# A change to a kernel

A Trainium2 kernel in Tile for eight cores. Each change is traced through the code before it is run; then its result is given, and at the end why.

## The inputs

From the reference program:

~~~python
kernel_name = 'mk_seq_postln_d1_jaxref_r8_66d5f3'
~~~

The reference program's inputs, by name, type and shape, before any split over the cores:

~~~text
L0_attn_x: bfloat16 [2, 2048, 128]
L0_attn_ln_gamma: bfloat16 [128]
L0_attn_ln_beta: bfloat16 [128]
L0_attn_in_proj_w: bfloat16 [512, 128]
L0_attn_conv_w: bfloat16 [256, 1, 4]
L0_attn_conv_b: bfloat16 [256]
L0_attn_x_proj_w: bfloat16 [96, 256]
L0_attn_dt_proj_w: bfloat16 [256, 64]
L0_attn_dt_proj_b: bfloat16 [256]
L0_attn_A_log: bfloat16 [256, 16]
L0_attn_D: bfloat16 [256]
L0_attn_out_proj_w: bfloat16 [128, 256]
L0_ffn_Wg: bfloat16 [128, 8]
L0_ffn_bg: bfloat16 [8]
L0_ffn_W1: bfloat16 [8, 128, 512]
L0_ffn_b1: bfloat16 [8, 512]
L0_ffn_W2: bfloat16 [8, 512, 128]
L0_ffn_b2: bfloat16 [8, 128]
~~~

## The kernel

This version passes the check below.

~~~python
import numpy as np
import ml_dtypes
import concourse.bass as bass
import concourse.tile as tile
from concourse import mybir
F32 = mybir.dt.float32
BF = mybir.dt.bfloat16
HF = mybir.dt.float16
ACTF = mybir.ActivationFunctionType
ALU = mybir.AluOpType
ALL8 = [list(range(8))]
def input_shard_spec():
    return {"L0_attn_x": ("core_a", None, None)}
def _tables():
    un = np.zeros((128, 4, 2, 128))
    red = np.zeros((128, 4, 2, 128))
    for b in range(2):
        for c in range(4):
            for h in range(2):
                for a in range(16):
                    for nh in range(2):
                        src = b * 64 + c * 16 + a
                        dst = nh * 64 + b * 32 + h * 16 + a
                        un[src, c, h, dst] = 1
                        red[dst, c, h, src] = 1
    first = np.zeros((128, 512))
    sb = np.zeros((128, 2), np.float32)
    first[:, 0:128] = np.eye(128)
    first[:, 128:256] = 2 * np.eye(128)
    first[:, 256:320] = np.vstack([np.eye(64), np.eye(64)])
    first[:, 384:512] = np.eye(128)
    first[127, 384:512] -= 1
    sb[:127, 0] = 1
    sb[127, 1] = 1
    bf = ml_dtypes.bfloat16
    return first.astype(bf), sb, un.reshape(128, 1024).astype(bf), red.reshape(128, 1024).astype(bf)
def kernel(tc, ins, outs):
    nc = tc.nc
    I = {k.replace("L0_attn_", "").replace("L0_ffn_", "f_"): v for k, v in ins.items()}
    I = {k: v[tuple(slice(None) for _ in v.shape)] for k, v in I.items()}
    out = outs[0][:, :, :]
    first_np, sb_np, un_np, red_np = _tables()
    t_sb = nc.inline_tensor(sb_np, name="t_sb")
    t_first = nc.inline_tensor(first_np, name="t_first")
    t_un = nc.inline_tensor(un_np, name="t_un")
    t_red = nc.inline_tensor(red_np, name="t_red")
    t_mask = nc.inline_tensor(np.array([[0.0], [1.0], [1.0], [1.0]], np.float32), name="t_mask")
    pid = nc.sync.partition_id()
    c = pid % 4
    from contextlib import ExitStack
    with ExitStack() as st:
        W = st.enter_context(tc.tile_pool(name="w", bufs=1))
        S = st.enter_context(tc.tile_pool(name="s", bufs=1))
        R = st.enter_context(tc.tile_pool(name="r", bufs=2))
        D = st.enter_context(tc.tile_pool(name="dr", bufs=1, space=bass.MemoryType.DRAM))
        PA = st.enter_context(tc.tile_pool(name="pa", bufs=2, space=bass.MemoryType.PSUM))
        PB = st.enter_context(tc.tile_pool(name="pb", bufs=2, space=bass.MemoryType.PSUM))
        PC = st.enter_context(tc.tile_pool(name="pc", bufs=1, space=bass.MemoryType.PSUM))
        PD = st.enter_context(tc.tile_pool(name="pd", bufs=2, space=bass.MemoryType.PSUM))
        PE_ = st.enter_context(tc.tile_pool(name="pe", bufs=1, space=bass.MemoryType.PSUM))
        xt = S.tile([128, 4, 128], BF, name="xt")
        xh = S.tile([12, 128], BF, name="xh")
        tab = W.tile([128, 512], BF, name="tab")
        sbt = W.tile([128, 2], F32, name="sbt")
        w1p = W.tile([128, 8, 512], HF, name="w1p")
        pre = W.tile([128, 2], F32, name="pre")
        eps6 = W.tile([128, 1], F32, name="eps6")
        identb, id2, redA, shift = tab[:, 0:128], tab[:, 128:256], tab[:, 256:384], tab[:, 384:512]
        win = W.tile([128, 2, 2, 128], BF, name="win")
        cw = W.tile([128, 2, 4], BF, name="cw")
        vec = W.tile([128, 8], BF, name="vec")
        xpw = W.tile([96, 256], BF, name="xpw")
        dtw = W.tile([128, 2, 64], BF, name="dtw")
        opw = W.tile([128, 256], BF, name="opw")
        alog = W.tile([128, 8], BF, name="alog")
        unw = W.tile([128, 8, 128], BF, name="unw")
        redw = W.tile([128, 8, 128], BF, name="redw")
        maskt = W.tile([128, 1], F32, name="maskt")
        w1 = W.tile([128, 8, 512], BF, name="w1")
        w2 = W.tile([128, 8, 4, 128], BF, name="w2")
        b2 = W.tile([128, 8, 128], BF, name="b2")
        wg = W.tile([128, 8], BF, name="wg")
        bgt = W.tile([1, 8], BF, name="bgt")
        bgf = W.tile([1, 8], F32, name="bgf")
        wgf = W.tile([128, 8], F32, name="wgf")
        warm = W.tile([128, 512], BF, name="warm")
        identh = W.tile([128, 128], HF, name="identh")
        identf = W.tile([128, 128], F32, name="identf")
        xperm = W.tile([96, 96], BF, name="xperm")
        vecf = W.tile([128, 8], F32, name="vecf")
        ones_b = W.tile([128, 128], BF, name="ones_b")
        ones_f = W.tile([1, 128], F32, name="ones_f")
        nhalf = W.tile([128, 8], F32, name="nhalf")
        none8 = W.tile([128, 8], F32, name="none8")
        dg = W.tile([128, 8, 128], BF, name="dg")
        wz = W.tile([128, 2, 128], HF, name="wz")
        xpt = W.tile([128, 2, 96], BF, name="xpt")
        dtt = W.tile([64, 2, 128], BF, name="dtt")
        owt = W.tile([128, 2, 128], BF, name="owt")
        A = W.tile([128, 8], F32, name="A")
        st6 = S.tile([128, 5, 6], F32, name="st6")
        mv = S.tile([128, 5, 2], F32, name="mv")
        rstd = S.tile([128, 5], F32, name="rstd")
        hT = S.tile([128, 4, 131], HF, name="hT")
        uc = S.tile([128, 2, 4, 128], HF, name="uc")
        sz = S.tile([128, 2, 4, 128], BF, name="sz")
        xd = S.tile([96, 512], HF, name="xd")
        dd = S.tile([128, 4, 2, 2, 128], BF, name="dd")
        uD = S.tile([128, 2, 4, 128], BF, name="uD")
        NA = 3
        ab = [S.tile([128, 8, 514], F32, name=f"ab{i}") for i in range(NA)]
        dbb = [S.tile([128, 8, 514], BF, name=f"dbb{i}") for i in range(2)]
        hsb = [S.tile([128, 8, 514], BF, name=f"hsb{i}") for i in range(2)]
        bcb = [S.tile([128, 2, 8, 512], HF, name=f"bcb{i}") for i in range(2)]
        zt = ab[2][:, 0:2, 2:514]
        xn = bcb[1][:, 0, 0:2, :].rearrange("p j t -> p (j t)")[:, 0:640].rearrange("p (k t) -> p k t", k=5)
        wconv = bcb[1][:, 1, 0:2, :].rearrange("p h (k d) -> p h k d", k=4)
        rc = [S.tile([128, 2, 2, 128], BF, name=f"rc{k}") for k in range(4)]
        bcd = [D.tile([32, 8, 128], HF, name=f"bcd{k}") for k in range(4)]
        yr = [S.tile([128, 256], BF, name=f"yr{k}") for k in range(4)]
        ev = [S.tile([128, 8, 128], BF, name=f"ev{k}") for k in range(4)]
        x1 = S.tile([128, 4, 128], F32, name="x1")
        x1T = S.tile([128, 4, 128], HF, name="x1T")
        acc = S.tile([128, 4, 128], F32, name="acc")
        wgt = S.tile([128, 4, 8], F32, name="wgt")
        fo = S.tile([128, 4, 128], BF, name="fo")
        shared = [t[:] for t in rc + bcd + yr + ev]
        EN = mybir.EngineType
        with tc.collective(replica_groups=ALL8, shared_outs=shared, sems=16) as cc, tc.manual_schedule(
            engines={EN.Pool, EN.DVE, EN.Activation, EN.PE, EN.SP}
        ):
            sm = cc.sems
            x = I["x"]
            ap = bass.AP
            nc.scalar.dma_start(out=cw[:], in_=I["conv_w"].rearrange("(h p) o k -> p h (o k)", p=128))
            nc.scalar.dma_start(out=tab[:], in_=t_first[:, :])
            nc.scalar.dma_start(out=win[:].rearrange("p q h m -> p (q h) m"), in_=I["in_proj_w"].rearrange("(g p) m -> p g m", p=128))
            v0 = x[0, bass.ds(c * 128, 128), :]
            nc.sync.dma_start(
                out=xt[:], in_=ap(v0.tensor, v0.offset, [[128, 128], [512 * 128, 4], [1, 128]], runtime_checks=v0.runtime_checks)
            )
            vh = x[0, bass.ds(c * 128 + 509, 3), :]
            nc.sync.dma_start(
                out=xh[3:12, :], in_=ap(vh.tensor, vh.offset, [[512 * 128, 3], [128, 3], [1, 128]], runtime_checks=vh.runtime_checks)
            )
            nc.sync.dma_start(out=xh[0:3, :], in_=x[0, bass.ds((c * 128 + 2045) % 2048, 3), :])
            nc.scalar.dma_start(out=xpw[:], in_=I["x_proj_w"][:, :])
            nc.scalar.dma_start(out=dtw[:], in_=I["dt_proj_w"].rearrange("(h p) m -> p h m", p=128))
            for i, nm in enumerate(["ln_gamma", "ln_beta"]):
                nc.gpsimd.dma_start(out=vec[:, i : i + 1], in_=I[nm].unsqueeze(1))
            for i, nm in enumerate(["conv_b", "dt_proj_b", "D"]):
                nc.gpsimd.dma_start(out=vec[:, 2 + 2 * i : 4 + 2 * i], in_=I[nm].rearrange("(h p) -> p h", p=128))
            nc.sync.dma_start(out=maskt[:], in_=t_mask[bass.ds(c, 1), :].to_broadcast([128, 1]))
            nc.sync.dma_start(out=unw[:].rearrange("p a b -> p (a b)"), in_=t_un[:, :])
            for nh in range(2):
                for b in range(2):
                    va = I["A_log"][bass.ds(pid * 16, 16), nh * 8 : nh * 8 + 8]
                    nc.sync.dma_start(
                        out=alog[nh * 64 + b * 32 : nh * 64 + b * 32 + 32, :],
                        in_=ap(va.tensor, va.offset, [[128 * 16, 2], [16, 16], [1, 8]], runtime_checks=va.runtime_checks),
                    )
            nc.scalar.dma_start(out=opw[:], in_=I["out_proj_w"][:, :])
            w2v = I["f_W2"].rearrange("e (q h) d -> h e q d", h=128)
            nc.sync.dma_start(out=w1[:], in_=I["f_W1"].rearrange("e d h -> d e h"))
            nc.sync.dma_start(out=w2[:, 0:4], in_=w2v[:, 0:4])
            nc.sync.dma_start(out=redw[:].rearrange("p a b -> p (a b)"), in_=t_red[:, :])
            nc.vector.memset(warm[:], 0.0)
            scr = [PD.tile([128, 512], F32, name="pd")]
            def keep(n):
                for _ in range(n):
                    nc.tensor.matmul(scr[0][:], warm[:, 0:128], warm[:], start=True, stop=True)
            keep(10)
            nc.gpsimd.memset(nhalf[:], -0.5)
            nc.gpsimd.memset(eps6[:], 1e-6)
            nc.gpsimd.memset(none8[:], -1.0)
            nc.scalar.activation(pre[:, 0:1], warm[:, 0:1], ACTF.Sqrt)
            nc.gpsimd.tensor_copy(vecf[:], vec[:])
            nc.vector.tensor_copy(identh[:], identb)
            nc.vector.tensor_copy(xperm[:, 0:64], identb[0:96, 0:64])
            nc.vector.tensor_copy(
                xperm[:, 64:96].rearrange("p (n q j) -> p n q j", n=2, q=2),
                identb[0:96, 64:96].rearrange("p (q n j) -> p n q j", n=2, q=2),
            )
            nc.vector.memset(mv[:, 4, :], 1.0)
            nc.vector.tensor_tensor(
                out=dg[:],
                in0=identb.unsqueeze(1).to_broadcast([128, 8, 128]),
                in1=cw[:].rearrange("p h k -> p (h k)").unsqueeze(2).to_broadcast([128, 8, 128]),
                op=ALU.mult,
            )
            for h in range(2):
                ps = PA.tile([128, 4, 128], F32, name="ps")
                nc.tensor.matmul(ps[:], win[:, 0, h, :], dg[:, 4 * h : 4 * h + 4, :], start=True, stop=True)
                nc.scalar.copy(wconv[:, h], ps[:])
            pw_ = PC.tile([128, 4, 128], F32, name="py")
            for h in range(2):
                nc.tensor.matmul(pw_[:, h, :], win[:, 1, h, :], identb, start=True, stop=True)
            for k in range(4):
                nc.vector.bn_stats(st6[:, k, :], xt[:, k, :])
            nc.vector.bn_stats(st6[0:12, 4, :], xh[:])
            for k in range(4):
                nc.vector.bn_aggr(mv[:, k, :], st6[:, k, :])
            nc.vector.bn_aggr(mv[0:12, 4, :], st6[0:12, 4, :])
            nc.scalar.activation(rstd[:], mv[:, :, 1], ACTF.Sqrt, bias=eps6[:, 0:1])
            nc.vector.reciprocal(rstd[:], rstd[:])
            pe1 = PE_.tile([128, 4, 128], F32, name="pe")
            for h in range(2):
                nc.tensor.matmul(pe1[:, h, 0:96], xpw[:, h * 128 : h * 128 + 128], xperm[0:96, 0:96], start=True, stop=True)
                nc.tensor.matmul(pe1[0:64, 2 + h, :], dtw[:, h, :], identb, start=True, stop=True)
            nc.scalar.copy(xpt[:], pe1[:, 0:2, 0:96])
            nc.scalar.copy(dtt[:], pe1[0:64, 2:4, :])
            nc.scalar.activation(pre[:, 1:2], warm[:, 0:1], ACTF.Silu)
            keep(7)
            for k in range(4):
                nc.vector.tensor_scalar(xn[:, k, :], xt[:, k, :], mv[:, k, 0:1], rstd[:, k : k + 1], ALU.subtract, ALU.mult)
            nc.vector.tensor_scalar(xn[0:12, 4, :], xh[:], mv[0:12, 4, 0:1], rstd[0:12, 4:5], ALU.subtract, ALU.mult)
            ps = PD.tile([128, 4, 128], F32, name="pd")
            for k in range(4):
                nc.tensor.matmul(ps[:, k, :], xn[:, k, :], identh[:], start=True, stop=True)
            ps2 = PE_.tile([128, 512], F32, name="pe")
            nc.tensor.matmul(ps2[:, 0:12], xn[0:12, 4, :], identh[0:12, 0:12], start=True, stop=True)
            keep(4)
            nc.vector.tensor_scalar(hT[:, 0:2, 3:131], ps[:, 0:2], vecf[:, 0:1], vecf[:, 1:2], ALU.mult, ALU.add)
            nc.scalar.activation(hT[:, 2:4, 3:131], ps[:, 2:4], ACTF.Identity, bias=vecf[:, 1:2], scale=vecf[:, 0:1])
            nc.vector.tensor_scalar(
                hT[:, :, 0:3], ps2[:, 0:12].rearrange("p (k t) -> p k t", k=4), vecf[:, 0:1], vecf[:, 1:2], ALU.mult, ALU.add
            )
            nc.vector.tensor_scalar_mul(hT[:, 0, 0:3], hT[:, 0, 0:3], maskt[:, 0:1])
            nc.vector.tensor_copy(wz[:], pw_[:, 0:2, :])
            for h in range(2):
                ps = PA.tile([128, 4, 128], F32, name="ps")
                for kk in range(4):
                    nc.tensor.matmul(ps[:], wconv[:, h, kk, :], hT[:, :, kk : kk + 128], start=(kk == 0), stop=(kk == 3))
                nc.scalar.activation(uc[:, h], ps[:], ACTF.Silu, bias=vecf[:, 2 + h : 3 + h])
            pz = [PC.tile([128, 512], F32, name="py"), PE_.tile([128, 512], F32, name="pe")]
            for h in range(2):
                nc.tensor.matmul(pz[h][:], wz[:, h, :], hT[:, :, 3:131], start=True, stop=True)
            px = PD.tile([128, 512], F32, name="pd")
            for h in range(2):
                nc.tensor.matmul(px[0:96, :], xpt[:, h, :], uc[:, h], start=(h == 0), stop=(h == 1))
            nc.vector.tensor_copy(xd[0:64, :], px[0:64, :])
            nc.vector.tensor_copy(xd[64:96, :], px[64:96, :])
            n0 = n1 = 0
            for k in range(4):
                n0 = cc.remote_dma_broadcast_einops(bcd[k][:], xd[64:96, k * 128 : k * 128 + 128], remote_sem=sm[k], repeat="R n t -> S n R t")
            for h in range(2):
                ps = PA.tile([128, 4, 128], F32, name="ps")
                nc.tensor.matmul(ps[:], dtt[:, h, :], xd[0:64, :], start=True, stop=True)
                nc.scalar.activation(dd[:, :, 0, h, :], ps[:], ACTF.Softplus, bias=vecf[:, 4 + h : 5 + h])
            for h in range(2):
                nc.vector.tensor_tensor(out=dd[:, :, 1, h, :], in0=dd[:, :, 0, h, :], in1=uc[:, h], op=ALU.mult)
            for k in range(4):
                n1 = cc.remote_dma_broadcast_einops(
                    rc[k][:].rearrange("p a b d -> p (a b d)"),
                    dd[:, k].rearrange("p a b d -> p (a b d)"),
                    remote_sem=sm[4 + k],
                    rearrange="R (S a) f -> S (R a) f",
                    sizes={"a": 16},
                )
            for k in range(4):
                cc.wait_inc(sm[k], n0, acquire=[bcd[k][:]])
                cc.wait_inc(sm[4 + k], n1, acquire=[rc[k][:]])
            keep(8)
            for t in ab:
                nc.gpsimd.memset(t[:, :, 0:2], 0.0)
            for t in dbb:
                nc.gpsimd.memset(t[:, :, 0:2], 0.0)
            nc.gpsimd.memset(ones_b[:], 1.0)
            nc.gpsimd.memset(ones_f[:], 1.0)
            nc.gpsimd.memset(b2[:], 0.0)
            nc.scalar.activation(A[:], alog[:], ACTF.Exp)
            nc.vector.tensor_scalar_mul(A[:], A[:], -1.0)
            for h in range(2):
                nc.scalar.activation(zt[:, h], pz[h][:], ACTF.Tanh, scale=0.5)
            for h in range(2):
                nc.vector.tensor_scalar_mul(uD[:, h], uc[:, h], vecf[:, 6 + h : 7 + h])
            for h in range(2):
                nc.vector.scalar_tensor_tensor(
                    sz[:, h].rearrange("p k t -> p (k t)"), zt[:, h], 1.0, pz[h][:], ALU.add, ALU.mult
                )
            po_ = PD.tile([128, 4, 128], F32, name="pd")
            for h in range(2):
                nc.tensor.matmul(po_[:, h, :], opw[:, h * 128 : h * 128 + 128], identb, start=True, stop=True)
            nc.vector.tensor_scalar_mul(owt[:], po_[:, 0:2, :], 0.5)
            nc.vector.tensor_copy(identf[:], identb)
            def load_moe():
                nc.sync.dma_start(out=b2[0:1], in_=I["f_b2"].unsqueeze(0))
                nc.sync.dma_start(out=sbt[:], in_=t_sb[:, :])
                nc.sync.dma_start(out=wg[:], in_=I["f_Wg"][:, :])
                nc.sync.dma_start(out=bgt[:], in_=I["f_bg"].unsqueeze(0))
            def shift_w1(e):
                p = PA.tile([128, 512], F32, name="ps")
                nc.tensor.matmul(p[:], shift, w1[:, e, :], start=True, stop=True)
                nc.scalar.copy(w1p[0:127, e, :], p[0:127])
            def load_bc(k, q, lo=0, hi=8):
                bc = bcb[k % 2]
                for nh in range(2):
                    for b in range(2):
                        p0 = nh * 64 + b * 32
                        src = bcd[k][q * 8 + nh * 16 + lo : q * 8 + nh * 16 + hi, 4 * b : 4 * b + 4, :]
                        src = src.rearrange("n c t -> n (c t)").unsqueeze(0).to_broadcast([32, hi - lo, 512])
                        nc.sync.dma_start(out=bc[p0 : p0 + 32, q, lo:hi], in_=src)
            pdl = {}
            dut = {}
            pdu = {}
            def unperm_u(k):
                pdu[k] = PA.tile([128, 512], F32, name="ps")
                unperm_(k, 1, pdu[k])
                dut[k] = R.tile([128, 512], BF, name="du", bufs=4)
                nc.scalar.copy(dut[k][:], pdu[k][:])
            def unperm_d(k):
                pdl[k] = PB.tile([128, 512], F32, name="pb")
                unperm_(k, 0, pdl[k])
            def unperm_(k, q, pp):
                for c4 in range(4):
                    for h in range(2):
                        nc.tensor.matmul(
                            pp[:, c4 * 128 : c4 * 128 + 128], unw[:, c4 * 2 + h, :], rc[k][:, q, h, :], start=(h == 0), stop=(h == 1)
                        )
            def exp_(n):
                k, j = divmod(n, 8)
                nc.scalar.activation(ab[k % NA][:, j, 2:514], pdl[k][:], ACTF.Exp, scale=A[:, j : j + 1])
            def db(p, eng):
                k, q = divmod(p, 4)
                eng.tensor_tensor(
                    out=dbb[k % 2][:, 2 * q : 2 * q + 2, 2:514],
                    in0=dut[k][:].unsqueeze(1).to_broadcast([128, 2, 512]),
                    in1=bcb[k % 2][:, 0, 2 * q : 2 * q + 2],
                    op=ALU.mult,
                )
            def col(p):
                k, q = divmod(p, 4)
                if k:
                    nc.vector.tensor_copy(dbb[k % 2][:, 2 * q : 2 * q + 2, 1:2], hsb[(k - 1) % 2][:, 2 * q : 2 * q + 2, 513:514])
            def scan(n):
                k, j = divmod(n, 8)
                nc.vector.tensor_tensor_scan(hsb[k % 2][:, j], ab[k % NA][:, j], dbb[k % 2][:, j], 0.0, ALU.mult, ALU.add)
            def hc2(n):
                k, j = divmod(n, 8)
                nc.vector.tensor_tensor(
                    out=dbb[k % 2][:, j : j + 2, 2:514], in0=hsb[k % 2][:, j : j + 2, 2:514], in1=bcb[k % 2][:, 1, j : j + 2], op=ALU.mult
                )
            def hcs(ms):
                ms = list(ms)
                while ms:
                    if len(ms) > 1 and ms[1] == ms[0] + 1:
                        hc2(ms[0])
                        ms = ms[2:]
                    else:
                        hc(ms.pop(0), nc.vector)
            def hc(n, eng):
                k, j = divmod(n, 8)
                eng.tensor_tensor(out=dbb[k % 2][:, j, 2:514], in0=hsb[k % 2][:, j, 2:514], in1=bcb[k % 2][:, 1, j], op=ALU.mult)
            py = {}
            cnt = {}
            def red(n):
                k, j = divmod(n, 8)
                i = cnt.get(k, 0)
                cnt[k] = i + 1
                if n >= 29:
                    for h in range(2):
                        for c4 in range(4):
                            nc.tensor.matmul(
                                py[k][:, h * 128 : h * 128 + 128],
                                redw[:, c4 * 2 + h, :],
                                dbb[k % 2][:, j, 2 + c4 * 128 : 2 + c4 * 128 + 128],
                                start=False,
                                stop=(n == 31 and c4 == 3 and h == 1),
                                skip_group_check=True,
                            )
                    if n == 31:
                        ycopy(k, py[k])
                    return
                last = 7 if k < 3 else 4
                if i == 0:
                    py[k] = PC.tile([128, 512], F32, name="py")
                p = py[k]
                nc.tensor.matmul(p[:], redA, dbb[k % 2][:, j, 2:514], start=(i == 0), stop=(i == last))
                if i == last:
                    ya = R.tile([128, 512], BF, name="ya")
                    nc.scalar.copy(ya[:], p[:])
                    py[k] = ya
            def ycopy(k, p):
                ys = R.tile([128, 256], BF, name="ys")
                nc.scalar.copy(ys[:], p[:, 0:256])
                py[k] = ys
            def red2(k):
                p = PA.tile([128, 512], F32, name="ps") if k < 3 else PC.tile([128, 512], F32, name="py")
                for h in range(2):
                    for c4 in range(4):
                        nc.tensor.matmul(
                            p[:, h * 128 : h * 128 + 128],
                            redw[:, c4 * 2 + h, :],
                            py[k][:, c4 * 128 : c4 * 128 + 128],
                            start=(c4 == 0 and h == 0),
                            stop=(k < 3 and c4 == 3 and h == 1),
                            skip_group_check=True,
                        )
                if k == 3:
                    py[k] = p
                    return
                ycopy(k, p)
            def ysend(k):
                n = cc.remote_dma_broadcast_einops(yr[k][:], py[k][:], remote_sem=sm[8 + k], rearrange="R (S a) f -> S (R a) f", sizes={"a": 16})
                cc.wait_inc(sm[8 + k], n, acquire=[yr[k][:]])
            s3 = {}
            def s3a(k):
                yg = R.tile([128, 2, 128], BF, name="yg")
                nc.vector.tensor_tensor(out=yg[:], in0=yr[k][:].rearrange("p (h t) -> p h t", h=2), in1=sz[:, :, k, :], op=ALU.mult)
                s3[k] = (s3[k], yg)
            def s3a_pre(k):
                po = PE_.tile([128, 512], F32, name="pe")
                po = po[:, 0:128]
                nc.tensor.matmul(po, id2, xt[:, k, :], start=True, stop=False)
                for h in range(2):
                    nc.tensor.matmul(po, uD[:, h, k, :], owt[:, h, :], start=False, stop=False)
                s3[k] = po
            def s3a_pe(k):
                po, yg = s3[k]
                for h in range(2):
                    nc.tensor.matmul(po, yg[:, h, :], owt[:, h, :], start=False, stop=(h == 1))
                s3[k] = po
            def ln_stats(src):
                s6 = R.tile([128, 6], F32, name="s6")
                m2 = R.tile([128, 2], F32, name="m2")
                nc.vector.bn_stats(s6[:], src)
                nc.vector.bn_aggr(m2[:], s6[:])
                rs = R.tile([128, 1], F32, name="rs")
                nc.vector.tensor_scalar_add(rs[:], m2[:, 1:2], 1e-5)
                nc.gpsimd.tensor_tensor(out=rs[:], in0=rs[:], in1=nhalf[:, 0:1], op=ALU.pow)
                return m2, rs
            def s3b(k):
                s3[k] = (s3[k],) + ln_stats(s3[k])
            def s3c(k):
                po, m2, rs = s3[k]
                nc.vector.tensor_scalar(x1[:, k, :], po, m2[:, 0:1], rs[:, 0:1], ALU.subtract, ALU.mult)
            def s3c_pe(k):
                pt = PE_.tile([128, 512], F32, name="pe")[:, 0:128]
                nc.tensor.transpose(pt, x1[:, k, :], identf[:])
                x1Tf = R.tile([128, 128], F32, name="x1Tf")
                nc.scalar.activation(x1T[:, k, :], pt, ACTF.Identity, bias=sbt[:, 1:2], scale=sbt[:, 0:1])
                nc.scalar.copy(x1Tf[:], pt)
                s3[k] = x1Tf
            def s3c_lg(k):
                x1Tf = s3[k]
                pg = PE_.tile([128, 512], F32, name="pe")
                nc.tensor.matmul(pg[:, 0:8], x1Tf[:], wgf[:], start=True, stop=False)
                nc.tensor.matmul(pg[:, 0:8], ones_f[:], bgf[:], start=False, stop=True)
                s3[k] = pg
            def s3d(k):
                pg = s3[k]
                m8 = R.tile([128, 8], F32, name="m8")
                nc.vector.max(m8[:], pg[:, 0:8])
                nm = R.tile([128, 1], F32, name="nm")
                nc.vector.tensor_scalar_mul(nm[:], m8[:, 0:1], -0.5)
                th = R.tile([128, 8], F32, name="th")
                nc.scalar.activation(th[:], pg[:, 0:8], ACTF.Tanh, bias=nm[:, 0:1], scale=0.5)
                lg = R.tile([128, 8], F32, name="lg")
                nc.scalar.copy(lg[:], pg[:, 0:8])
                pg = lg
                s3[k] = (pg, m8, th)
            def s3e(k):
                pg, m8, th = s3[k]
                if k < 2:
                    t1 = R.tile([128, 8], F32, name="t1")
                    t2 = R.tile([128, 8], F32, name="t2")
                    t3 = R.tile([128, 1], F32, name="t3")
                    P = nc.gpsimd
                    P.tensor_scalar(t1[:], th[:], -1.0, 1.0, ALU.mult, ALU.add)
                    P.tensor_tensor(out=t1[:], in0=t1[:], in1=none8[:], op=ALU.pow)
                    P.tensor_scalar_add(t2[:], th[:], 1.0)
                    P.tensor_tensor(out=t2[:], in0=t2[:], in1=t1[:], op=ALU.mult)
                    P.tensor_tensor(out=t1[:, 0:4], in0=t2[:, 0:4], in1=t2[:, 4:8], op=ALU.add)
                    P.tensor_tensor(out=t1[:, 4:6], in0=t1[:, 0:2], in1=t1[:, 2:4], op=ALU.add)
                    P.tensor_tensor(out=t3[:], in0=t1[:, 4:5], in1=t1[:, 5:6], op=ALU.add)
                    P.tensor_tensor(out=t3[:], in0=t3[:], in1=none8[:, 0:1], op=ALU.pow)
                    P.tensor_scalar(t1[:], pg[:, 0:8], m8[:, 1:2], t3[:, 0:1], ALU.is_ge, ALU.mult)
                    P.tensor_tensor(out=wgt[:, k, :], in0=t1[:], in1=t2[:], op=ALU.mult)
                    return
                dn = R.tile([128, 8], F32, name="dn")
                nc.vector.tensor_scalar(dn[:], th[:], -1.0, 1.0, ALU.mult, ALU.add)
                nc.vector.reciprocal(dn[:], dn[:])
                ex = R.tile([128, 8], F32, name="ex")
                su = R.tile([128, 1], F32, name="su")
                nc.vector.scalar_tensor_tensor(ex[:], th[:], 1.0, dn[:], ALU.add, ALU.mult, accum_out=su[:])
                nc.vector.reciprocal(su[:], su[:])
                nc.vector.scalar_tensor_tensor(ex[:], pg[:, 0:8], m8[:, 1:2], ex[:], ALU.is_ge, ALU.mult)
                nc.vector.tensor_scalar_mul(wgt[:, k, :], ex[:], su[:, 0:1])
            gts = {}
            pos = {}
            def moe1(k, e):
                ph = PA.tile([128, 4, 128], F32, name="ps")
                for q in range(4):
                    nc.tensor.matmul(ph[:, q, :], w1p[:, e, q * 128 : q * 128 + 128], x1T[:, k, :], start=True, stop=True)
                g = R.tile([128, 4, 128], BF, name="g", bufs=6)
                nc.scalar.activation(g[:], ph[:], ACTF.Gelu)
                gts[k, e] = g
            banks = []
            accp = []
            scaled = {}
            used = [0]
            owner = {}
            def moe2(k, e):
                if not banks:
                    banks.extend([PD.tile([128, 512], F32, name="pd"), PD.tile([128, 512], F32, name="pd"), PB.tile([128, 512], F32, name="pb")])
                    accp.append(PB.tile([128, 512], F32, name="pb"))
                i = used[0] % len(banks)
                if owner.get(i) in pos:
                    moe_dve(*owner[i])
                owner[i] = (k, e)
                po = banks[i][:, 0:128]
                used[0] += 1
                nc.tensor.matmul(po, ones_b[:], b2[:, e, :], start=True, stop=False)
                for q in range(4):
                    nc.tensor.matmul(po, gts[k, e][:, q, :], w2[:, e, q, :], start=False, stop=(q == 3))
                pos[k, e] = po
            def moe_pe(k, e):
                if e < 8:
                    moe1(k, e)
                if e >= 1:
                    moe2(k, e - 1)
            def moe_dve(k, e):
                if (k, e) not in pos:
                    return
                if k < 2:
                    sc = R.tile([128, 128], HF, name="sc", bufs=4)
                    nc.scalar.activation(sc[:], pos.pop((k, e)), ACTF.Identity, scale=wgt[:, k, e : e + 1])
                    scaled[k, e] = sc
                    return
                nc.vector.scalar_tensor_tensor(
                    acc[:, k, :], pos.pop((k, e)), wgt[:, k, e : e + 1], x1[:, k, :] if e == 0 else acc[:, k, :], ALU.mult, ALU.add
                )
            def moe_acc(k, e):
                o = accp[0][:, k * 128 : k * 128 + 128]
                nc.tensor.matmul(o, identh[:], scaled[k, e][:], start=(e == 0), stop=False, skip_group_check=True)
                if e == 7:
                    nc.tensor.matmul(o, identf[:], x1[:, k, :], start=False, stop=True, skip_group_check=True)
            def facc(k):
                return accp[0][:, k * 128 : k * 128 + 128] if k < 2 else acc[:, k, :]
            def fin_a(k):
                s3[k] = ln_stats(facc(k))
            ov = out.rearrange("b (k c p) d -> b k p c d", k=4, c=4, p=128)
            def fin_b(k):
                m2, rs = s3[k]
                nc.vector.tensor_scalar(fo[:, k, :], facc(k), m2[:, 0:1], rs[:, 0:1], ALU.subtract, ALU.mult)
            def fin_c(k):
                n = cc.remote_dma_broadcast_einops(ev[k][:], fo[:, k, :], remote_sem=sm[12 + k], repeat="R p f -> S p R f")
                cc.wait_inc(sm[12 + k], n, acquire=[ev[k][:]])
                for b in range(2):
                    nc.sync.dma_start(out=ov[b, k], in_=ev[k][:, 4 * b : 4 * b + 4, :])
            load_bc(0, 0, 0, 4)
            load_bc(0, 0, 4, 8)
            load_bc(0, 1)
            load_bc(1, 0)
            load_bc(1, 1)
            unperm_u(0)
            unperm_d(0)
            db(0, nc.vector)
            for n in range(8):
                exp_(n)
                if n == 3:
                    unperm_u(1)
                    unperm_d(1)
            for n in range(8, 16):
                exp_(n)
                if n == 9:
                    unperm_u(2)
                    unperm_d(2)
            for n in range(16, 24):
                exp_(n)
                if n == 17:
                    unperm_u(3)
            load_moe()
            nc.gpsimd.dma_start(out=w1p[127:128], in_=I["f_b1"].unsqueeze(0))
            for p in range(1, 4):
                db(p, nc.gpsimd)
            nc.gpsimd.tensor_tensor(out=uD[:], in0=uD[:], in1=sz[:], op=ALU.mult)
            load_bc(2, 0)
            nc.sync.dma_start(out=w2[:, 4:8], in_=w2v[:, 4:8])
            slots = {}
            pslots = {}
            mslots = {}
            def put(n, f, *a):
                slots.setdefault(n, []).append((f, a))
            def putp(n, f, *a):
                pslots.setdefault(n, []).append((f, a))
            for k in range(3):
                putp((13, 20, 28)[k], s3a_pre, k)
            for k, tt in ((0, (13, 14, 15, 17, 18, 18, 19, 20)), (1, (20, 21, 22, 24, 25, 25, 26, 27)), (2, (28, 29, 29, 30, 31, 99, 99, 99))):
                for f, p_, n in zip((s3a, s3a_pe, s3b, s3c, s3c_pe, s3c_lg, s3d, s3e), (0, 1, 0, 0, 1, 1, 0, 0), tt):
                    (putp if p_ else put)(n, f, k)
            mcount = {19: 1, 20: 1, 21: 2, 22: 1, 23: 2, 24: 1, 25: 1, 26: 1, 27: 1, 28: 2, 29: 2, 30: 2}
            todo = [(k, e) for k in range(2) for e in range(9)]
            aslots = {}
            cslots = {}
            for n in sorted(mcount):
                for _ in range(mcount[n]):
                    k, e = todo.pop(0)
                    mslots.setdefault(n, []).append((k, e))
                    if e >= 1:
                        at = max(n + 1, 21 + 7 * k)
                        aslots.setdefault(at, []).append((k, e - 1))
                        cslots.setdefault(at + 1, []).append((k, e - 1))
            rest = todo
            on_pool = {8, 12, 16, 20, 24, 25, 26, 27, 28, 30}
            pool_q = []
            dve_q = []
            red_q = []
            for n in range(32):
                k, j = divmod(n, 8)
                if n % 2 == 0 and n // 2 + 4 < 16:
                    db(n // 2 + 4, nc.gpsimd)
                for m in [m for m in pool_q if m <= n - 1]:
                    hc(m, nc.gpsimd)
                    pool_q.remove(m)
                if n == 10:
                    unperm_d(3)
                if n % 2 and (n + 1) // 2 < 16:
                    col((n + 1) // 2)
                scan(n)
                (pool_q if n in on_pool else dve_q).append(n)
                red_q.append(n)
                if j == 7:
                    hcs(dve_q)
                    dve_q = []
                for f, a_ in pslots.get(n, ()):
                    f(*a_)
                for m in [m for m in red_q if m not in dve_q and m <= n - 3 - (m in on_pool) or (j == 0 and m < n) or (n == 30 and m < 29)]:
                    red(m)
                    red_q.remove(m)
                if j == 1 and k >= 1:
                    red2(k - 1)
                if n == 31:
                    moe1(2, 0)
                    moe1(2, 1)
                    red2(3)
                    red(29)
                    red_q = [30, 31]
                if 10 <= n < 18:
                    exp_(n + 14)
                    shift_w1(n - 10)
                if n == 16:
                    nc.scalar.copy(bgf[:], bgt[:])
                    nc.scalar.copy(wgf[:], wg[:])
                if n < 15:
                    keep(2)
                elif n == 15:
                    scr[0] = PB.tile([128, 512], F32, name="pb")
                for k_, e in cslots.get(n, ()):
                    moe_acc(k_, e)
                for k_, e in aslots.get(n, ()):
                    moe_dve(k_, e)
                for k_, e in mslots.get(n, ()):
                    moe_pe(k_, e)
                for f, a_ in slots.get(n, ()):
                    f(*a_)
                if 15 <= n < 19:
                    keep(1)
                lag = 2 if n < 6 else 1
                ms = [m for m in dve_q if m <= n - lag]
                if ms and (len(ms) > 1 or ms[0] + 1 in on_pool or ms[0] <= n - 3 or n >= 29):
                    hcs(ms)
                    dve_q = [m for m in dve_q if m not in ms]
                if j == 2 and k >= 1:
                    ysend(k - 1)
                if n == 10:
                    load_bc(2, 1)
                    load_bc(3, 0)
                if j == 7 and k == 1:
                    load_bc(3, 1)
            for m in red_q:
                red(m)
            ysend(3)
            s3c_lg(2)
            moe2(2, 0)
            for k, e in cslots.get(32, ()):
                moe_acc(k, e)
            for k, e in rest:
                moe_pe(k, e)
            s3d(2)
            moe_pe(2, 2)
            s3a_pre(3)
            fin_a(0)
            for k, e in rest:
                moe_dve(k, e - 1)
            for k, e in rest:
                moe_acc(k, e - 1)
            s3e(2)
            moe_pe(2, 3)
            moe_dve(2, 0)
            s3a(3)
            s3a_pe(3)
            moe_pe(2, 4)
            fin_b(0)
            fin_c(0)
            s3b(3)
            moe_dve(2, 1)
            moe_dve(2, 2)
            moe_pe(2, 5)
            s3c(3)
            moe_pe(2, 6)
            s3c_pe(3)
            moe_dve(2, 3)
            moe_pe(2, 7)
            fin_a(1)
            moe_dve(2, 4)
            s3c_lg(3)
            moe_dve(2, 5)
            s3d(3)
            fin_b(1)
            fin_c(1)
            moe_pe(2, 8)
            moe_dve(2, 6)
            s3e(3)
            banks.append(PC.tile([128, 512], F32, name="py"))
            moe_pe(3, 0)
            moe_dve(2, 7)
            moe_pe(3, 1)
            fin_a(2)
            moe_pe(3, 2)
            moe_dve(3, 0)
            moe_pe(3, 3)
            moe_dve(3, 1)
            fin_b(2)
            fin_c(2)
            moe_pe(3, 4)
            moe_dve(3, 2)
            for e in range(5, 9):
                moe_pe(3, e)
                moe_dve(3, e - 2)
            moe_dve(3, 7)
            fin_a(3)
            fin_b(3)
            fin_c(3)
~~~

## The check

Each version is built for the chip and then run in the instruction-level simulator with its race detector on. The run must end, and the outputs must be finite and agree with the reference within bounds. A version can fail by a data race, a semaphore race, a deadlock, NaN or inf, wrong values, a read of memory that it has not written, or a refusal by the build. The simulator fills memory that was never written with NaN and refuses most reads of bytes that still belong to an earlier tile. Tile gives a tile its slot at its first write; tiles of one tag take their slots in the order in which the code first writes them, while other ready work may be reordered; a deadlock over slots is found when the kernel is built.

## Change 1, to the kernel above

~~~diff
--- before.py
+++ after.py
@@ -91,7 +91,6 @@
         ones_b = W.tile([128, 128], BF, name="ones_b")
         ones_f = W.tile([1, 128], F32, name="ones_f")
         nhalf = W.tile([128, 8], F32, name="nhalf")
-        none8 = W.tile([128, 8], F32, name="none8")
         dg = W.tile([128, 8, 128], BF, name="dg")
         wz = W.tile([128, 2, 128], HF, name="wz")
         xpt = W.tile([128, 2, 96], BF, name="xpt")
@@ -172,7 +171,6 @@
             keep(10)
             nc.gpsimd.memset(nhalf[:], -0.5)
             nc.gpsimd.memset(eps6[:], 1e-6)
-            nc.gpsimd.memset(none8[:], -1.0)
             nc.scalar.activation(pre[:, 0:1], warm[:, 0:1], ACTF.Sqrt)
             nc.gpsimd.tensor_copy(vecf[:], vec[:])
             nc.vector.tensor_copy(identh[:], identb)
@@ -461,31 +459,27 @@
                 s3[k] = (pg, m8, th)
             def s3e(k):
                 pg, m8, th = s3[k]
-                if k < 2:
-                    t1 = R.tile([128, 8], F32, name="t1")
-                    t2 = R.tile([128, 8], F32, name="t2")
-                    t3 = R.tile([128, 1], F32, name="t3")
-                    P = nc.gpsimd
-                    P.tensor_scalar(t1[:], th[:], -1.0, 1.0, ALU.mult, ALU.add)
-                    P.tensor_tensor(out=t1[:], in0=t1[:], in1=none8[:], op=ALU.pow)
-                    P.tensor_scalar_add(t2[:], th[:], 1.0)
-                    P.tensor_tensor(out=t2[:], in0=t2[:], in1=t1[:], op=ALU.mult)
-                    P.tensor_tensor(out=t1[:, 0:4], in0=t2[:, 0:4], in1=t2[:, 4:8], op=ALU.add)
-                    P.tensor_tensor(out=t1[:, 4:6], in0=t1[:, 0:2], in1=t1[:, 2:4], op=ALU.add)
-                    P.tensor_tensor(out=t3[:], in0=t1[:, 4:5], in1=t1[:, 5:6], op=ALU.add)
-                    P.tensor_tensor(out=t3[:], in0=t3[:], in1=none8[:, 0:1], op=ALU.pow)
-                    P.tensor_scalar(t1[:], pg[:, 0:8], m8[:, 1:2], t3[:, 0:1], ALU.is_ge, ALU.mult)
-                    P.tensor_tensor(out=wgt[:, k, :], in0=t1[:], in1=t2[:], op=ALU.mult)
-                    return
                 dn = R.tile([128, 8], F32, name="dn")
-                nc.vector.tensor_scalar(dn[:], th[:], -1.0, 1.0, ALU.mult, ALU.add)
-                nc.vector.reciprocal(dn[:], dn[:])
+                V = nc.vector
+                ops = [
+                    lambda: V.tensor_scalar(dn[:], th[:], -1.0, 1.0, ALU.mult, ALU.add),
+                    lambda: V.reciprocal(dn[:], dn[:]),
+                    lambda: V.scalar_tensor_tensor(ex[:], th[:], 1.0, dn[:], ALU.add, ALU.mult, accum_out=su[:]),
+                    lambda: V.reciprocal(su[:], su[:]),
+                    lambda: V.scalar_tensor_tensor(ex[:], pg[:, 0:8], m8[:, 1:2], ex[:], ALU.is_ge, ALU.mult),
+                    lambda: V.tensor_scalar_mul(wgt[:, k, :], ex[:], su[:, 0:1]),
+                ]
                 ex = R.tile([128, 8], F32, name="ex")
                 su = R.tile([128, 1], F32, name="su")
-                nc.vector.scalar_tensor_tensor(ex[:], th[:], 1.0, dn[:], ALU.add, ALU.mult, accum_out=su[:])
-                nc.vector.reciprocal(su[:], su[:])
-                nc.vector.scalar_tensor_tensor(ex[:], pg[:, 0:8], m8[:, 1:2], ex[:], ALU.is_ge, ALU.mult)
-                nc.vector.tensor_scalar_mul(wgt[:, k, :], ex[:], su[:, 0:1])
+                if k < 2:
+                    drips.extend(ops)
+                else:
+                    for f in ops:
+                        f()
+            drips = []
+            def drip():
+                if drips:
+                    drips.pop(0)()
             gts = {}
             pos = {}
             def moe1(k, e):
@@ -589,7 +583,7 @@
             for k, tt in ((0, (13, 14, 15, 17, 18, 18, 19, 20)), (1, (20, 21, 22, 24, 25, 25, 26, 27)), (2, (28, 29, 29, 30, 31, 99, 99, 99))):
                 for f, p_, n in zip((s3a, s3a_pe, s3b, s3c, s3c_pe, s3c_lg, s3d, s3e), (0, 1, 0, 0, 1, 1, 0, 0), tt):
                     (putp if p_ else put)(n, f, k)
-            mcount = {19: 1, 20: 1, 21: 2, 22: 1, 23: 2, 24: 1, 25: 1, 26: 1, 27: 1, 28: 2, 29: 2, 30: 2}
+            mcount = {21: 1, 22: 1, 23: 2, 24: 1, 25: 2, 26: 1, 27: 1, 28: 1, 29: 1, 30: 2}
             todo = [(k, e) for k in range(2) for e in range(9)]
             aslots = {}
             cslots = {}
@@ -598,11 +592,11 @@
                     k, e = todo.pop(0)
                     mslots.setdefault(n, []).append((k, e))
                     if e >= 1:
-                        at = max(n + 1, 21 + 7 * k)
+                        at = max(n + 1, 24 + 7 * k)
                         aslots.setdefault(at, []).append((k, e - 1))
                         cslots.setdefault(at + 1, []).append((k, e - 1))
             rest = todo
-            on_pool = {8, 12, 16, 20, 24, 25, 26, 27, 28, 30}
+            on_pool = {8, 16, 20, 24, 25, 26, 27, 28, 30}
             pool_q = []
             dve_q = []
             red_q = []
@@ -618,21 +612,21 @@
                 if n % 2 and (n + 1) // 2 < 16:
                     col((n + 1) // 2)
                 scan(n)
+                drip()
                 (pool_q if n in on_pool else dve_q).append(n)
                 red_q.append(n)
                 if j == 7:
                     hcs(dve_q)
                     dve_q = []
                 for f, a_ in pslots.get(n, ()):
-                    f(*a_)
+                    if n < 31:
+                        f(*a_)
                 for m in [m for m in red_q if m not in dve_q and m <= n - 3 - (m in on_pool) or (j == 0 and m < n) or (n == 30 and m < 29)]:
                     red(m)
                     red_q.remove(m)
                 if j == 1 and k >= 1:
                     red2(k - 1)
                 if n == 31:
-                    moe1(2, 0)
-                    moe1(2, 1)
                     red2(3)
                     red(29)
                     red_q = [30, 31]
@@ -661,6 +655,7 @@
                 if ms and (len(ms) > 1 or ms[0] + 1 in on_pool or ms[0] <= n - 3 or n >= 29):
                     hcs(ms)
                     dve_q = [m for m in dve_q if m not in ms]
+                drip()
                 if j == 2 and k >= 1:
                     ysend(k - 1)
                 if n == 10:
@@ -668,51 +663,60 @@
                     load_bc(3, 0)
                 if j == 7 and k == 1:
                     load_bc(3, 1)
+            s3c_pe(2)
             for m in red_q:
                 red(m)
             ysend(3)
+            banks.append(PC.tile([128, 512], F32, name="py"))
+            moe1(2, 0)
             s3c_lg(2)
-            moe2(2, 0)
+            moe1(2, 1)
+            s3d(2)
+            s3a_pre(3)
             for k, e in cslots.get(32, ()):
                 moe_acc(k, e)
+            for k, e in aslots.get(32, ()):
+                moe_dve(k, e)
+            fin_a(0)
+            pend = list(cslots.get(33, ()))
             for k, e in rest:
                 moe_pe(k, e)
-            s3d(2)
+                if e >= 1:
+                    if pend:
+                        moe_acc(*pend.pop(0))
+                    moe_dve(k, e - 1)
+                    pend.append((k, e - 1))
+            s3e(2)
+            moe2(2, 0)
             moe_pe(2, 2)
-            s3a_pre(3)
-            fin_a(0)
-            for k, e in rest:
-                moe_dve(k, e - 1)
-            for k, e in rest:
-                moe_acc(k, e - 1)
-            s3e(2)
-            moe_pe(2, 3)
             moe_dve(2, 0)
             s3a(3)
             s3a_pe(3)
-            moe_pe(2, 4)
+            moe_pe(2, 3)
             fin_b(0)
             fin_c(0)
             s3b(3)
+            for k, e in pend:
+                moe_acc(k, e)
             moe_dve(2, 1)
+            moe_pe(2, 4)
             moe_dve(2, 2)
+            s3c(3)
             moe_pe(2, 5)
-            s3c(3)
+            s3c_pe(3)
+            fin_a(1)
+            moe_dve(2, 3)
             moe_pe(2, 6)
-            s3c_pe(3)
-            moe_dve(2, 3)
-            moe_pe(2, 7)
-            fin_a(1)
             moe_dve(2, 4)
             s3c_lg(3)
-            moe_dve(2, 5)
-            s3d(3)
             fin_b(1)
             fin_c(1)
+            s3d(3)
+            moe_pe(2, 7)
+            moe_dve(2, 5)
+            s3e(3)
             moe_pe(2, 8)
             moe_dve(2, 6)
-            s3e(3)
-            banks.append(PC.tile([128, 512], F32, name="py"))
             moe_pe(3, 0)
             moe_dve(2, 7)
             moe_pe(3, 1)
~~~

### Trace

1. The diff, hunk by hunk.
 - `none8` (tile and memset) goes.
 - `s3e`: the GpSimd branch for k<2, with tags `t1`, `t2`, `t3`, goes. Six Vector lambdas are either run at once (k≥2) or queued in `drips` (k<2). Tags `dn`, `ex`, `su`, and `wgt[:, k, :]`.
 - `mcount` starts at 21, and `at` becomes `max(n + 1, 24 + 7 * k)`. Touches tags `g` and `sc`, `banks`, `accp`.
 - `on_pool` loses 12.
 - Two `drip()` calls per iteration. `pslots` is skipped at n=31. `moe1(2, 0)` and `moe1(2, 1)` leave the loop.
 - Tail: `s3c_pe(2)` after the loop, the `py` bank appended early, the leftover expert work interleaved through `pend`, the rest reordered.

2. Removed names. `none8` was read only by the two `pow` lines of the removed branch; `ln_stats` uses `nhalf`, which keeps its memset. `t1`, `t2`, `t3` and `P` had no other reader. Closed.

3. Do the lambdas see their variables? `ex` and `su` are assigned after the list is built, but within the same call and before any lambda runs. Each call of `s3e` has its own `k`, `pg`, `m8`, `th`, so queued work for k=0 does not turn into k=1. `drips` is defined in `kernel` before the first call. The Vector operands are SBUF tiles (`lg`, `th`, `m8`), and k≥2 already ran these instructions.

4. Is `wgt` written before it is read? `s3e(0)` is in `slots` at n=20. The end of 20 issues op 1, n=21 ops 2 and 3, n=22 ops 4 and 5, and n=23 op 6, after `scan`. So `wgt[:, 0, :]` is issued at 23. `s3e(1)` at 27: op 1 at 27, 2 and 3 at 28, 4 and 5 at 29, op 6 at 30. The readers in `aslots` start at 24 and 31. The queue is empty between the two and at the end.

5. Can an eviction in `moe2` call `moe_dve` before those points? `mcount` runs out as follows, with three banks:
 - 21: (0,0), `moe1` only.
 - 22: `moe2(0,0)` in bank 0. 23: (0,1) in bank 1 and (0,2) in bank 2.
 - 24: `aslots` empties all three first, then (0,3) takes bank 0.
 - 25: (0,3) emptied, then (0,4) and (0,5) in banks 1 and 2. 26: those emptied, (0,6) in bank 0. 27: emptied, (0,7) in bank 1.
 - 28: (0,7) emptied; (1,0) `moe1` only. 29: (1,0) in bank 2. 30: (1,1) and (1,2) in banks 0 and 1.
 - 31: all three emptied.
 No eviction fires early. The `sum` of `mcount` is 13 of 18, so `rest` is (1,4) to (1,8).

6. Tag `sc`, four slots. At 24 three are written; at 25 `cslots` comes before `aslots`, so three are consumed before the next. At 26 (0,3) is consumed, then two are written. At 31 three are written, consumed by `cslots.get(32, ())` after the loop. `aslots.get(32)` and `cslots.get(33)` are empty, since k=1 always gets `at` = 31. In `rest` each `moe_acc` trails by one. At most three live; no slot wait closes a cycle.

7. Accumulator bank. `moe_acc(0, 7)` with its `x1` matmul falls at n=29; `moe_acc(1, 0)`, whose `start` clears the bank, comes after the loop. The Trainium skill, on PSUM, says such a first matmul clears the written bits of the whole bank and not the data. Group 0 is complete and is only read by `fin_a(0)` and `fin_b(0)`. Groups e=1..7 of k=1 follow in order: `pend` issues 3 to 6 in the loop and 7 later. Reads by Vector of columns 0:128 and matmuls into 128:256 share a bank, but within one tile accesses by two engines are serialized. `fin_a(1)` stands after the `pend` loop. All eight experts reach it.

8. Does appending the bank change `% len(banks)` unsafely? `used[0]` is 11 at that point. `moe2(1,3)` gets 11%4=3, the new tile; (1,4) to (1,6) get 0, 1, 2, whose owners were popped at n=31; (1,7) gets 3, with (1,3) popped by `moe_dve(k, e - 1)`. Then `moe2(2,0)` 0, (2,1) 1, (2,2) 2, (2,3) 3, (2,4) 0. Owners are tested by index, and each is gone: `moe_dve(2, 0)` precedes `moe_pe(2, 5)`, `moe_dve(2, 2)` precedes `moe_pe(2, 7)`, `moe_dve(2, 3)` precedes `moe_pe(2, 8)`. So no result is overwritten.

9. The `py` tag has one slot. Its earlier tile is that of `red2(3)`, last accessed by `ycopy` in `red(31)`. The new tile is first written by `moe2(1,3)`, after `red` and `ysend(3)`, and `py[3]` is by then the SBUF tile `ys`. No deadlock.

10. `pe`, also one slot: `s3c(2)` at n=30 last reads `po`; `s3c_pe(2)` writes the next, read by two scalar ops; `s3c_lg(2)`, `s3d(2)`, then `s3a_pre(3)`. Each comes after the previous tile's last reader. In the old tail `s3a_pre(3)` also followed `s3d(2)`. `s3c_pe(2)` at n=31 is really skipped: `pslots` at 31 holds only it, so nothing else is lost. The 99 entries never run in the loop.

11. `x1T[:, 2, :]` is written by `s3c_pe(2)` before `moe1(2, 0)`. For tag `g` (six slots): live at loop end is (1,3); then (2,0), (2,1), (1,4), (1,5), (1,6), and (1,7) is the seventh. `moe2(1,3)` ran with (1,4), so a slot is free. `moe1(2, 2)` comes after `moe2(2, 0)`, and `moe1(2, 3)` after `moe2(2, 1)`. Closed.

12. `on_pool` without 12: n=12 joins `dve_q`. At n=11 `hc2(9)`, at n=13 `hc2(11)` covering j=3 and 4, both scanned by n=12. At n=15 the flush does `hc2(13)` and `hc(15)`. No pair crosses a chunk. Every `red` of chunk 1 is issued by n=16, while `db(14)` rewrites j=4,5 of `dbb[1]` at n=20. `load_bc(3, 1)` at n=15 stays behind the flush.

13. Statistics tags with two slots: `fin_a(0)`, `fin_b(0)`, `s3b(3)`, `s3c(3)`, `fin_a(1)`, `fin_b(1)`, `fin_a(2)`. Each pair is read before its slot returns. `m8`, `th`, `lg`: `s3d(2)` reuses those of k=0, last read at n=22 (`wgt` op at 23 reads only `ex`, `su`). `s3e(2)` precedes `moe_dve(2, 0)`, and `s3e(3)` precedes `moe_dve(3, 0)`. `dn`, `ex`, `su` are first written in call order.

14. Values: `th` = tanh of half of a non-positive number, so `1 - th` is at least 1 and the reciprocal is finite. Formula equals the removed one. The remote sends keep the order 0 to 3 with their own semaphores.

15. Nothing found. The riskiest access is the Scalar read of `wgt[:, 0, :]` at n=24, closed by the sixth `drip()` at n=23; next is the early `py` bank, closed by `ycopy` in `red(31)`. The forecast is a pass, with some doubt left for slot timing.

Verdict before the run: it passes the check (chance of passing: 88 in 100).

### Result

The version passed the check.

## Why change 1 passed

A near version deadlocked:

~~~text
concourse.bass_interp.DeadlockException: Deadlock detected!
Tile sc_1179 (needed by I-1180, InstActivation from kernel.py::521) is waiting for a slot of tag 'sc' (without tag= or offset=, a tile's tag is its name) of pool 'r' (bufs=4); all of that tag's slots are held by sc_1129, sc_1143, sc_1157, sc_1172.
If the tiles on a line above must be live at the same time, raise bufs= for their tag or give some of them another tag.
Core 0, ins I-1196, InstActivation from kernel.py::490 deadlocked waiting for instruction I-1180, InstActivation from kernel.py::521 to start in instruction I-1196
[cut]
~~~

From that version to this one:

~~~diff
--- before.py
+++ after.py
@@ -678,11 +678,15 @@
             for k, e in aslots.get(32, ()):
                 moe_dve(k, e)
-            moe2(2, 0)
             fin_a(0)
+            pend = list(cslots.get(33, ()))
             for k, e in rest:
                 moe_pe(k, e)
-                if (k, e - 1) in pos:
+                if e >= 1:
+                    if pend:
+                        moe_acc(*pend.pop(0))
                     moe_dve(k, e - 1)
+                    pend.append((k, e - 1))
             s3e(2)
+            moe2(2, 0)
             moe_pe(2, 2)
             moe_dve(2, 0)
@@ -693,8 +697,6 @@
             fin_c(0)
             s3b(3)
-            for k, e in cslots.get(33, ()):
+            for k, e in pend:
                 moe_acc(k, e)
-            for k, e in rest:
-                moe_acc(k, e - 1)
             moe_dve(2, 1)
             moe_pe(2, 4)
~~~

The place most likely to break is tag `sc`, which has `bufs=4`. For k<2, `moe_dve` writes an `sc` tile and only `moe_acc` releases it. `mcount` now sums to 13 of 18, so `rest` holds (1,4) to (1,8), and five tiles, (1,3) to (1,7), are written in the tail.

The passing loop runs `moe_acc(*pend.pop(0))` before each `moe_dve(k, e - 1)` but the first, when `pend` is still empty because `cslots.get(33, ())` holds nothing. Each earlier tile has its reader issued before the next tile is written, and only (1,7) is left in `pend`.

In the near version all five writes came first. Their `moe_acc` calls stood after `s3b(3)`. The diff also moves `moe2(2, 0)`, which uses no `sc` tile. At its old place it took bank 3, so `moe2(1, 6)` would have evicted it through `moe_dve(2, 0)` before `s3e(2)` had written `wgt[:, 2, :]`; that is a separate fault, which the message does not report. The message shows four slots held (`sc_1129`, `sc_1143`, `sc_1157`, `sc_1172`) and `sc_1179` waiting. These are likely experts 3 to 6, with 7 waiting.

I-1196 waits behind I-1180, likely a Gelu on the same Activation queue. Likely closing edge: the matmuls of `moe2(2, 2)` need that Gelu and precede `moe_acc` on the tensor queue.

The message states the rule: a tile waits until one of its tag's slots is released. The code supplies the order. The unchanged kernel had only (1,8) in `rest`, so one tail write.

On a chip. No chip run of this version is shown, and a pass in the simulator leaves that open.

The trace in hindsight. The forecast was right. Step 6 decided it: "In `rest` each `moe_acc` trails by one", and "At most three live" recounts correctly, with three tiles at n=24, three at n=31 and one at a time in the tail loop. Steps 5, 8 and 12 also recount: 11 second-stage calls before the fourth bank is used, and no undrained owner. Step 15 ranked the `wgt` read and the early `py` bank as the riskiest accesses, while the near version broke on `sc`. The pass settles the doubt over slot timing.

To carry over. When work moves from a scheduled loop into a tail, count how many tiles of a tag are written before the first reader that frees one, and check whether that reader sits behind an engine queue that the waiting write blocks.
